# A change to a kernel

A Trainium2 kernel in Tile for eight cores. Each change is traced through the code before it is run; then its result is given, and at the end why.

## The inputs

From the reference program:

~~~python
kernel_name = 'mk_seq_postln_d1_jaxref_r8_30e129'
~~~

The reference program's inputs, by name, type and shape, before any split over the cores:

~~~text
L0_attn_x: bfloat16 [16, 512, 128]
L0_attn_w_qkv: bfloat16 [128, 384]
L0_attn_b_qkv: bfloat16 [384]
L0_attn_w_proj: bfloat16 [128, 128]
L0_attn_b_proj: bfloat16 [128]
L0_ffn_attn_nw: bfloat16 [128]
L0_ffn_attn_nb: bfloat16 [128]
L0_ffn_wg: bfloat16 [128, 8]
L0_ffn_inter_w: bfloat16 [8, 128, 512]
L0_ffn_inter_b: bfloat16 [8, 512]
L0_ffn_output_w: bfloat16 [8, 512, 128]
L0_ffn_output_b: bfloat16 [8, 128]
L0_ffn_res_inter_w: bfloat16 [128, 512]
L0_ffn_res_inter_b: bfloat16 [512]
L0_ffn_res_output_w: bfloat16 [512, 128]
L0_ffn_res_output_b: bfloat16 [128]
L0_ffn_res_coef: bfloat16 [128, 2]
~~~

## The kernel

This version passes the check below.

~~~python
import math
from contextlib import ExitStack, nullcontext
import concourse.tile as tile
from concourse import bass, mybir
from concourse.libnrt import (
    PhysicalAddress,
    get_dma_mask_from_physical,
    logical_to_physical_core_id,
)
F32 = mybir.dt.float32
BF = mybir.dt.bfloat16
F16 = mybir.dt.float16
I32 = mybir.dt.int32
ALU = mybir.AluOpType
AF = mybir.ActivationFunctionType
AX = mybir.AxisListType
NE = 8
NB = 15
ND = NB - NE
SL = NB * 64
CAP = 1024
ISQ = 128.0 ** -0.5
GROUP = [list(range(8))]
def input_shard_spec():
    cores = ("core_a", "core_b", "hbm")
    return {"L0_attn_x": (cores, None, None), "L0_ffn_inter_w": (cores, None, None),
            "L0_ffn_inter_b": (cores, None), "L0_ffn_output_w": (cores, None, None)}
def kernel(tc, ins, outs):
    nc = tc.nc
    V, S, G, PE, SP = nc.vector, nc.scalar, nc.gpsimd, nc.tensor, nc.sync
    out = outs[0]
    x = ins["L0_attn_x"]
    pid = nc.vector.partition_id()
    with ExitStack() as es:
        cp = es.enter_context(tc.tile_pool(name="const", bufs=1))
        wp = es.enter_context(tc.tile_pool(name="work", bufs=2))
        pp = es.enter_context(tc.psum_pool(name="ps", bufs=4))
        def ct(shape, dt, name):
            return cp.tile(shape, dt, name=name)
        def wt(shape, dt, name, bufs=None):
            return wp.tile(shape, dt, name=name)
        def ps(b, shape=(128, 512), dt=F32):
            return pp.tile(list(shape), dt, name=f"ps{b}", bufs=2 if b == "x" else 3)
        cnt_mine = ct([16, NE], F32, "cnt_mine")
        cnt_all = ct([16, 8, NE], F32, "cnt_all")
        recv = ct([128, 8, 2, 512], BF, "recv")
        xb = [ct([128, 4, 128], BF, f"xb{b}") for b in range(2)]
        SP.dma_start(out=xb[0][:], in_=x[0].rearrange("(p j) d -> p j d", j=4))
        wqkv = ct([128, 384], BF, "wqkv")
        S.dma_start(out=wqkv[:], in_=ins["L0_attn_w_qkv"][:, :])
        wpj = ct([128, 128], BF, "wpj")
        S.dma_start(out=wpj[:], in_=ins["L0_attn_w_proj"][:, :])
        bcol = ct([128, 3], BF, "bcol")
        SP.dma_start(out=bcol[:], in_=ins["L0_attn_b_qkv"].rearrange("(c p) -> p c", p=128))
        bprow = ct([1, 128], BF, "bprow")
        S.dma_start(out=bprow[:], in_=ins["L0_attn_b_proj"].rearrange("(o d) -> o d", o=1))
        SP.dma_start(out=xb[1][:], in_=x[1].rearrange("(p j) d -> p j d", j=4))
        ncol = ct([128, 2], BF, "ncol")
        SP.dma_start(out=ncol[:, 0:1], in_=ins["L0_ffn_attn_nw"].rearrange("(p o) -> p o", o=1))
        SP.dma_start(out=ncol[:, 1:2], in_=ins["L0_ffn_attn_nb"].rearrange("(p o) -> p o", o=1))
        w1r = ct([128, 512], BF, "w1r")
        SP.dma_start(out=w1r[:], in_=ins["L0_ffn_inter_w"][0])
        b1 = ct([1, 512], BF, "b1")
        SP.dma_start(out=b1[:], in_=ins["L0_ffn_inter_b"][:, :])
        Wm = ct([128, 1024], BF, "Wm")
        S.dma_start(out=Wm[:, 512:1024].rearrange("p (c m) -> p c m", c=4),
                    in_=ins["L0_ffn_output_w"][0].rearrange("(c p) m -> p c m", p=128))
        W = ct([128, NE, 1024], BF, "W")
        Wf = W[:].rearrange("p e i -> p (e i)")
        wgc = ct([128, 10], BF, "wgc")
        SP.dma_start(out=wgc[:, 0:8], in_=ins["L0_ffn_wg"][:, :])
        SP.dma_start(out=wgc[:, 8:10], in_=ins["L0_ffn_res_coef"][:, :])
        rb1 = ct([1, 512], BF, "rb1")
        SP.dma_start(out=rb1[:], in_=ins["L0_ffn_res_inter_b"].rearrange("(o d) -> o d", o=1))
        rw1r = ct([128, 512], BF, "rw1r")
        SP.dma_start(out=rw1r[:], in_=ins["L0_ffn_res_inter_w"][:, :])
        onesbf = ct([128, 128], BF, "onesbf")
        V.memset(onesbf[:], 1.0)
        identbf = ct([128, 128], BF, "identbf")
        G.affine_select(out=identbf[:], in_=onesbf[:], pattern=[[1, 128]], compare_op=ALU.is_equal,
                        fill=0.0, base=0, channel_multiplier=-1)
        ident32 = ct([128, 128], F32, "ident32")
        V.tensor_copy(ident32[:], identbf[:])
        ident16 = ct([128, 128], F16, "ident16")
        V.tensor_copy(ident16[:], identbf[:])
        ones32 = ct([16, 128], F32, "ones32")
        V.memset(ones32[:], 1.0 / 16.0)
        epsc = ct([128, 3], F32, "epsc")
        V.memset(epsc[:, 0:1], 1e-5)
        V.memset(epsc[:, 1:2], 1e-17)
        V.memset(epsc[:, 2:3], -math.log(2.0))
        avg32 = ct([128, 128], F32, "avg32")
        V.memset(avg32[:], 1.0 / 128.0)
        m64 = ct([128, NE], F32, "m64")
        V.memset(m64[:], -64.0)
        erank = ct([128, NE], F32, "erank")
        G.iota(erank[:], pattern=[[-1, NE]], base=NE, channel_multiplier=0, allow_small_or_imprecise_dtypes=True)
        lstrict = ct([128, 128], BF, "lstrict")
        G.affine_select(out=lstrict[:], in_=onesbf[:], pattern=[[1, 128]], compare_op=ALU.is_gt,
                        fill=0.0, base=0, channel_multiplier=-1)
        lincl = ct([128, 128], BF, "lincl")
        G.affine_select(out=lincl[:], in_=onesbf[:], pattern=[[1, 128]], compare_op=ALU.is_ge,
                        fill=0.0, base=0, channel_multiplier=-1)
        def late_setup():
            with tc.issue_after(state[0]["wgf"].ins):
                G.dma_start(out=rw2[:], in_=ins["L0_ffn_res_output_w"].rearrange("(c p) m -> p c m", p=128))
                G.iota(e64[:], pattern=[[64, NE]], base=0, channel_multiplier=0, allow_small_or_imprecise_dtypes=True)
                G.iota(kend[:], pattern=[[64, ND], [-64, NE]], base=448 - 64, channel_multiplier=0,
                       allow_small_or_imprecise_dtypes=True)
                G.iota(pidx[:], pattern=[[0, 1]], base=0, channel_multiplier=1, allow_small_or_imprecise_dtypes=True)
                G.iota(iota_s[:], pattern=[[1, SL]], base=0, channel_multiplier=0, allow_small_or_imprecise_dtypes=True)
                G.iota(sidx[:], pattern=[[128, 8]], base=0, channel_multiplier=1, allow_small_or_imprecise_dtypes=True)
                G.dma_start(out=rb2[:], in_=ins["L0_ffn_res_output_b"].rearrange("(o d) -> o d", o=1))
                G.dma_start(out=b2[0:8, :], in_=ins["L0_ffn_output_b"][:, :])
                for b in range(2):
                    state[b]["eoT1"] = wt([128, 512], BF, "eoT1")
                    G.memset(state[b]["eoT1"][:, 448:512], 0.0)
                G.memset(mhalf[:], -0.5)
                G.memset(phalf[:], 0.5)
                G.memset(rtab[:, 0:8], 1.0)
                G.memset(rtab[:, 8:16], 0.0)
        rw1 = ct([128, 512], BF, "rw1")
        rw2 = ct([128, 4, 128], BF, "rw2")
        rb2 = ct([1, 128], BF, "rb2")
        rb2b = ct([128, 128], F32, "rb2b")
        b2 = ct([128, 128], BF, "b2")
        V.memset(b2[:], 0.0)
        iota_s = ct([128, SL], F16, "iota_s")
        sidx = ct([128, 8], F32, "sidx")
        kend = ct([128, ND, NE], F32, "kend")
        e64 = ct([128, NE], F32, "e64")
        pidx = ct([128, 1], F32, "pidx")
        mhalf = ct([128, 8], F32, "mhalf")
        phalf = ct([128, 8], F32, "phalf")
        rtab = ct([16, 16], F32, "rtab")
        ncf = ct([128, 2], F32, "ncf")
        nw, nb = ncf[:, 0:1], ncf[:, 1:2]
        dcol = ct([128, 1], F32, "dcol")
        fa = ct([128, 128], BF, "fa")
        avgbf = ct([1, 128], BF, "avgbf")
        V.memset(avgbf[:], 1.0 / 128)
        mv_all = ct([128, 2, 4, 2], F32, "mv_all")
        L_all = ct([128, 2, 4, 10], F32, "L_all")
        m8_all = ct([128, 2, 4], F32, "m8_all")
        wgf = ct([128, 10], F32, "wgf")
        wgn = ct([128, 10], F32, "wgn")
        lb = ct([128, 10], F32, "lb")
        S.preload_act_table_set("natural_log_exp_and_others")
        wT = ct([128, 3, 128], BF, "wT")
        p0 = ps("x", (128, 3, 128), BF)
        for i in range(3):
            PE.transpose(p0[:, i], wqkv[:, i * 128:(i + 1) * 128], identbf[:])
        V.tensor_copy(wT[:], p0[:])
        p1 = ps("x", (128, 512))
        PE.matmul(p1[:, 0:128], lhsT=wT[:, 0], rhs=wT[:, 1], start=True, stop=True)
        PE.matmul(p1[:, 128:256], lhsT=wT[:, 2], rhs=wpj[:], start=True, stop=True)
        mq16 = ct([128, 128], F16, "mq16")
        wvp16 = ct([128, 128], F16, "wvp16")
        cb = ct([128, 1], F32, "cb")
        cvb = ct([128, 128], F32, "cvb")
        V.tensor_copy(mq16[:], p1[:, 0:128])
        S.copy(wvp16[:], p1[:, 128:256])
        p2 = ps("x", (128, 512))
        PE.matmul(p2[:, 256:257], lhsT=wT[:, 1], rhs=bcol[:, 0:1], start=True, stop=True)
        V.tensor_copy(cb[:], p2[:, 256:257])
        PE.matmul(p2[:, 384:512], lhsT=bcol[:, 2:3].to_broadcast([128, 128]), rhs=wpj[:], start=True, stop=False)
        PE.matmul(p2[:, 384:512], lhsT=onesbf[0:1, :], rhs=bprow[:], start=False, stop=True)
        V.tensor_copy(cvb[:], p2[:, 384:512])
        state = [dict(), dict()]
        def scores(b):
            st = state[b]
            xT = wt([128, 512], F16, "xT")
            pt = ps(b, (128, 512), BF)
            for j in range(4):
                PE.transpose(pt[:, j * 128:(j + 1) * 128], xb[b][:, j], identbf[:])
            V.tensor_copy(xT[:], pt[:])
            g16 = wt([128, 512], F16, "g16")
            pg = ps(b)
            PE.matmul(pg[:], lhsT=mq16[:], rhs=xT[:], start=True, stop=True)
            S.activation(g16[:], pg[:], AF.Identity, bias=cb[:])
            v16 = wt([128, 4, 129], F16, "v16")
            V.memset(v16[:, :, 128:129], 1.0)
            nmax = wt([128, 4], BF, "nmax")
            for q in range(4):
                if q == 3 and b == 0:
                    project_v(0, xT, v16, st["pq"][2])
                pq = ps(b)
                with tc.issue_after(state[0]["pq"][2].ins) if b else nullcontext():
                    st.setdefault("pq", []).append(
                        PE.matmul(pq[:], lhsT=g16[:, q * 128:(q + 1) * 128], rhs=xT[:], start=True, stop=True))
                with tc.issue_after(state[0]["last_max"].ins) if b else nullcontext():
                    st["last_max"] = V.tensor_reduce(nmax[:, q:q + 1], pq[:], axis=AX.X, op=ALU.max, negate=True)
            st.update(xT=xT, g16=g16, v16=v16, nmax=nmax)
        def project_v(b, xT, v16, after):
            pv = ps("x", (128, 4, 128))
            with tc.issue_after(after.ins):
                for k in range(4):
                    PE.matmul(pv[:, k], lhsT=xT[:, k * 128:(k + 1) * 128], rhs=wvp16[:], start=True, stop=True)
            S.copy(v16[:, :, 0:128], pv[:])
        def softmax(b):
            st = state[b]
            xT, g16, v16, nmax = st["xT"], st["g16"], st["v16"], st["nmax"]
            pT = wt([128, 4, 512], F16, "pT")
            for k in range(4):
                pk = ps(b)
                h = k - 2
                with tc.issue_after(state[0]["yT_t"][h].ins if b else state[1]["pq"][3].ins) if h + b > 0 and h >= 0 else nullcontext():
                    PE.matmul(pk[:], lhsT=xT[:, k * 128:(k + 1) * 128], rhs=g16[:], start=True, stop=False)
                for q in range(4):
                    st["last_pk"] = PE.matmul(pk[:, q * 128:(q + 1) * 128], lhsT=nmax[:, q:q + 1].to_broadcast([128, 128]),
                                              rhs=identbf[:], start=False, stop=(q == 3))
                with tc.issue_after(state[0]["rr_exp"].ins) if b and h >= 0 else nullcontext():
                    st["last_exp"] = S.activation(pT[:, k], pk[:], AF.Exp, scale=ISQ)
            st["pT"] = pT
        def values(b):
            st = state[b]
            pT, v16, xcv = st["pT"], st["v16"], st["xcv_t"]
            y = wt([128, 4, 128], F32, "y")
            rs = wt([128, 4], F32, "rs")
            bst = wt([128, 4, 6], F32, "bst")
            mv = mv_all[:, b]
            for h in range(2):
                pa = ps(b, (128, 2, 256))
                for i in range(2):
                    j = 2 * h + i
                    for k in range(4):
                        with tc.issue_after(state[0]["yT_t"][1].ins) if b else nullcontext():
                            PE.matmul(pa[:, i, 0:129], lhsT=pT[:, k, j * 128:(j + 1) * 128], rhs=v16[:, k],
                                      start=(k == 0), stop=(k == 3))
                V.reciprocal(rs[:, 2 * h:2 * h + 2], pa[:, :, 128])
                for i in range(2):
                    j = 2 * h + i
                    V.scalar_tensor_tensor(y[:, j], pa[:, i, 0:128], rs[:, j:j + 1], xcv[:, j],
                                           op0=ALU.mult, op1=ALU.add)
                    V.bn_stats(bst[:, j], y[:, j])
                    V.bn_aggr(mv[:, j], bst[:, j])
            st.update(y=y, mv=mv)
        def logits(b):
            st = state[b]
            y, mv = st["y"], st["mv"]
            lv = wt([128, 4], F32, "lv")
            rr = wt([128, 4], F32, "rr")
            if b == 0:
                S.activation(lv[:], mv[:, :, 1], AF.Ln, bias=epsc[:, 1:2])
                st["rr_exp"] = S.activation(rr[:], lv[:], AF.Exp, scale=-0.5)
            else:
                G.tensor_scalar(lv[:], mv[:, :, 1], 1e-17, None, op0=ALU.add)
                G.tensor_tensor(rr[:], lv[:], mhalf[:, 0:4], op=ALU.pow)
            yT = wt([128, 512], F32, "yT")
            st["yT_t"], st["yT_copy"] = [], []
            for h in range(2):
                py = ps(b, (128, 2, 128))
                for i in range(2):
                    t = PE.transpose(py[:, i], y[:, 2 * h + i], ident32[:])
                st["yT_t"].append(t)
                st["yT_copy"].append(S.copy(yT[:, h * 256:(h + 1) * 256], py[:].rearrange("p j t -> p (j t)")))
            pl = ps(b, (128, 4, 10))
            for j in range(4):
                PE.matmul(pl[:, j], lhsT=yT[:, j * 128:(j + 1) * 128], rhs=wgn[:], start=True, stop=True)
            st.update(rr=rr, pl=pl)
        def standardize(b):
            st = state[b]
            mv, y, rr = st["mv"], st["y"], st["rr"]
            nm1 = wt([128, 4], F32, "nm1")
            G.tensor_tensor(nm1[:], mv[:, :, 0], rr[:], op=ALU.mult)
            G.tensor_scalar(nm1[:], nm1[:], -1.0, 1.0, op0=ALU.mult, op1=ALU.add)
            z16 = wt([128, 4, 128], BF, "z16")
            for j in (0, 1):
                with tc.issue_after(state[1]["last_exp"].ins):
                    S.activation(z16[:, j], y[:, j], AF.Identity, bias=nm1[:, j:j + 1], scale=rr[:, j:j + 1])
            for j in (2, 3):
                st["z16_last"] = G.tensor_scalar(z16[:, j], y[:, j], rr[:, j:j + 1], nm1[:, j:j + 1], op0=ALU.mult, op1=ALU.add)
            st["z16"] = z16
        def transpose_z(b):
            st = state[b]
            pz = ps(b, (128, 512), BF)
            for j in range(4):
                PE.transpose(pz[:, j * 128:(j + 1) * 128], st["z16"][:, j], identbf[:])
            aT16 = wt([128, 512], BF, "aT16")
            S.copy(aT16[:], pz[:])
            st["aT16"] = aT16
        def fold_n():
            G.tensor_copy(ncf[:], ncol[:])
            G.tensor_tensor(dcol[:], nb, nw, op=ALU.subtract)
            G.tensor_scalar(dcol[:], dcol[:], 1.0 / 128, None, op0=ALU.mult)
            fa_ = G.tensor_scalar(fa[:], identbf[:], nw, dcol[:], op0=ALU.mult, op1=ALU.add)
            with tc.issue_after(fa_.ins):
                for b in range(2):
                    state[b]["xcv_t"] = wt([128, 4, 128], F32, "xcv")
                    state[b]["xcv"] = G.tensor_tensor(state[b]["xcv_t"][:], xb[b][:],
                                                      cvb[:].unsqueeze(1).to_broadcast([128, 4, 128]), op=ALU.add)
            with tc.issue_after(state[1]["xcv"].ins):
                state[0]["wgf"] = G.tensor_scalar(wgf[:], wgc[:], nw, None, op0=ALU.mult)
        def fold_g():
            pw = ps("x", (128, 2, 10))
            with tc.issue_after(state[0]["last_pk"].ins):
                PE.matmul(pw[:, 0], lhsT=avg32[:], rhs=wgf[:], start=True, stop=True)
                PE.matmul(pw[:, 1], lhsT=ncol[:, 1:2].to_broadcast([128, 128]), rhs=wgc[:], start=True, stop=True)
            with tc.issue_after(state[0]["last_max"].ins):
                V.tensor_tensor(wgn[:], wgf[:], pw[:, 0], op=ALU.subtract)
                V.tensor_copy(lb[:], pw[:, 1])
        def fold_w(dst, w, b, after, after2=None):
            pf = ps("x")
            with tc.issue_after(after.ins):
                PE.matmul(pf[:], lhsT=fa[:], rhs=w, start=True, stop=False)
                PE.matmul(pf[:], lhsT=avgbf[:], rhs=b, start=False, stop=True)
            with tc.issue_after(after2.ins) if after2 else nullcontext():
                S.copy(dst, pf[:])
        def routing(b):
            st = state[b]
            L = L_all[:, b]
            V.tensor_tensor(L, st["pl"][:], st["rr"][:].unsqueeze(2).to_broadcast([128, 4, 10]), op=ALU.mult)
            V.tensor_tensor(L, L, lb[:].unsqueeze(1).to_broadcast([128, 4, 10]), op=ALU.add)
            L8 = L[:, :, 0:8]
            m8 = m8_all[:, b]
            V.tensor_reduce(m8, L8, axis=AX.X, op=ALU.max)
            m8b = m8.unsqueeze(2).to_broadcast([128, 4, 8])
            er = erank[:].unsqueeze(1).to_broadcast([128, 4, 8])
            t1 = wt([128, 4, 8], F32, "t1")
            V.tensor_tensor(t1[:], L8, m8b, op=ALU.is_equal)
            V.tensor_tensor(t1[:], t1[:], er, op=ALU.mult)
            ix = wt([128, 4], F32, "ix")
            V.tensor_reduce(ix[:], t1[:], axis=AX.X, op=ALU.max)
            mask = wt([128, 4, 8], BF, "mask")
            V.tensor_tensor(mask[:], er, ix[:].unsqueeze(2).to_broadcast([128, 4, 8]), op=ALU.is_equal)
            pc = ps(b, (128, 5, 8))
            for ji in range(4):
                PE.matmul(pc[:, 4], lhsT=onesbf[:], rhs=mask[:, ji], start=(ji == 0), stop=(ji == 3))
            for jo in range(4):
                for ji in range(4):
                    st["last_rank"] = PE.matmul(pc[:, jo], lhsT=(lincl if ji < jo else lstrict)[:], rhs=mask[:, ji],
                              start=(ji == 0), stop=(ji == 3))
            loc = pc[:, 0:4]
            em = wt([128, 4], F32, "em")
            V.tensor_scalar(em[:], ix[:], -64.0, 512.0, op0=ALU.mult, op1=ALU.add)
            pad = wt([128, NE], I32, "pad")
            V.tensor_scalar(pad[:], pc[:, 4], -1.0, 63.0, op0=ALU.add, op1=ALU.max)
            V.tensor_scalar(pad[:], pad[:], -64, None, op0=ALU.bitwise_and)
            dd = wt([128, NE + 1], F32, "dd")
            V.memset(dd[:, 0:1], 448.0)
            V.tensor_tensor_scan(dd[:, 1:NE + 1], m64[:], pad[:], 448.0, op0=ALU.add, op1=ALU.add)
            bc = lambda t: t.unsqueeze(1).to_broadcast([128, 4, 8])
            t3 = wt([128, 4, 8], F32, "t3")
            V.tensor_tensor(t3[:], mask[:], loc, op=ALU.mult)
            rank = wt([128, 4], F32, "rank")
            V.tensor_reduce(rank[:], t3[:], axis=AX.X, op=ALU.add)
            t2 = wt([128, 4, 8], F32, "t2")
            V.tensor_tensor(t2[:], mask[:], bc(dd[:, 0:NE]), op=ALU.mult)
            dm = wt([128, 4], F32, "dm")
            V.tensor_reduce(dm[:], t2[:], axis=AX.X, op=ALU.add)
            V.tensor_tensor(em[:], em[:], rank[:], op=ALU.add)
            pos = wt([128, 4], F32, "pos")
            V.scalar_tensor_tensor(pos[:], rank[:], 64.0, dm[:], op0=ALU.is_ge, op1=ALU.mult)
            V.tensor_tensor(pos[:], pos[:], em[:], op=ALU.add)
            pos16 = wt([128, 4], F16, "pos16")
            V.tensor_copy(pos16[:], pos[:])
            cmp = wt([128, ND, NE], F32, "cmp")
            V.tensor_tensor(cmp[:], kend[:], dd[:, 1:NE + 1].unsqueeze(1).to_broadcast([128, ND, NE]), op=ALU.is_ge)
            ebs = wt([128, ND], F32, "ebs")
            V.tensor_reduce(ebs[:], cmp[:], axis=AX.X, op=ALU.add)
            ebi = wt([1, 8], I32, "ebi")
            V.tensor_scalar(ebi[:, 0:ND], ebs[0:1, :], 7.0, None, op0=ALU.min)
            wov = wt([128, ND, 1024], BF, "wov")
            for k in range(ND):
                q = G if b and k < 3 else SP
                reg = q.value_load(ebi[0:1, k:k + 1], min_val=0, max_val=7)
                q.dma_start(out=wov[:, k], in_=Wf[:, bass.ds(reg * 1024, 1024)])
            P = wt([128, 4, SL], BF, "P")
            for lo, hi in ((0, 512), (512, SL)):
                for j in range(4):
                    st["last_P"] = V.tensor_scalar(P[:, j, lo:hi], iota_s[:, lo:hi], pos[:, j:j + 1], None, op0=ALU.is_equal)
            pb = ps(b)
            for j in range(4):
                PE.matmul(pb[:, j * 128:(j + 1) * 128], lhsT=pos16[:, j:j + 1].to_broadcast([128, 128]),
                          rhs=ident16[:], start=True, stop=True)
            posb = wt([128, 512], F16, "posb")
            S.copy(posb[:], pb[:])
            e1 = wt([128, NB], BF, "e1")
            G.tensor_copy(e1[:, 0:8], identbf[:, 0:8])
            G.tensor_scalar(e1[:, 8:NB], ebs[:], 7.0, pidx[:], op0=ALU.min, op1=ALU.is_equal)
            cnt = wt([128, NE], F32, "cnt")
            S.copy(cnt[:], pc[:, 4])
            st.update(mask=mask, cnt=cnt, rank=rank, wov=wov, e1=e1, P=P, posb=posb)
        def gate():
            L = L_all[:].rearrange("p b j e -> p (b j) e")
            mv = mv_all[:].rearrange("p b j t -> p (b j) t")
            m8 = m8_all[:].rearrange("p b j -> p (b j)")
            lv = ct([128, 8], F32, "lv8")
            sd = ct([128, 8], F32, "sd")
            with tc.issue_after(state[1]["z16_last"].ins):
                G.tensor_scalar(lv[:], mv[:, :, 1], 0.25, 0.25e-5, op0=ALU.mult, op1=ALU.add)
                G.tensor_tensor(sd[:], lv[:], phalf[:], op=ALU.pow)
            ef = ct([128, 8], F32, "ef")
            with tc.issue_after(state[1]["z16_last"].ins):
                G.tensor_scalar(ef[:], mv[:, :, 1], 1e-5 / 4, 1e-10 / 4, op0=ALU.mult, op1=ALU.add)
            sub = ct([128, 8, 10], F32, "sub")
            G.tensor_tensor(sub[:, :, 0:8], L[:, :, 0:8], m8.unsqueeze(2).to_broadcast([128, 8, 8]), op=ALU.subtract)
            m2 = ct([128, 8], F32, "m2")
            den = ct([128, 8, 10], F32, "den")
            gs = ct([128, 2, 8], F32, "gs")
            with tc.issue_after(state[1]["last_P"].ins):
                V.tensor_tensor(m2[:], L[:, :, 8], L[:, :, 9], op=ALU.max)
                V.tensor_tensor(sub[:, :, 8:10], L[:, :, 8:10], m2[:].unsqueeze(2).to_broadcast([128, 8, 2]),
                                op=ALU.subtract)
                with tc.issue_after(state[1]["gelu_set"].ins):
                    S.activation(sub[:], sub[:], AF.Tanh, scale=0.5)
                V.tensor_scalar(den[:], sub[:], -1.0, 1.0, op0=ALU.mult, op1=ALU.add)
                V.reciprocal(den[:], den[:])
                V.scalar_tensor_tensor(sub[:], sub[:], 1.0, den[:], op0=ALU.add, op1=ALU.mult)
                V.tensor_reduce(gs[:, 0], sub[:, :, 0:8], axis=AX.X, op=ALU.add)
                V.tensor_reduce(gs[:, 1], sub[:, :, 8:10], axis=AX.X, op=ALU.add)
                V.reciprocal(gs[:], gs[:])
            g1 = ct([128, 2, 8], F32, "g1")
            G.tensor_tensor(g1[:], gs[:], sd[:].unsqueeze(1).to_broadcast([128, 2, 8]), op=ALU.mult)
            c0 = ct([128, 8], F32, "c0")
            G.tensor_tensor(c0[:], sub[:, :, 8], g1[:, 1], op=ALU.mult)
            c1 = ct([128, 8], F32, "c1")
            G.tensor_tensor(c1[:], sub[:, :, 9], g1[:, 1], op=ALU.mult)
            state[1]["pool_last"] = G.tensor_tensor(c1[:], c1[:], gs[:, 0], op=ALU.mult)
            for b in range(2):
                state[b].update(c0=c0[:, 4 * b:4 * b + 4], c1=c1[:, 4 * b:4 * b + 4], ef=ef[:, 4 * b:4 * b + 4])
        def build_c(b):
            st = state[b]
            C = wt([128, 8, 512], BF, "C")
            for s in range(8):
                with tc.issue_after(state[1]["last_P"].ins):
                    V.tensor_scalar(C[:, s], st["posb"][:], sidx[:, s:s + 1], None, op0=ALU.is_equal)
            st["C"] = C
        order = dict(prev=None, cur=None)
        def section(after=None):
            order["prev"] = after or order["cur"]
        def mm(*args, **kw):
            with tc.issue_after(order["prev"].ins) if order["prev"] else nullcontext():
                order["cur"] = PE.matmul(*args, **kw)
            return order["cur"]
        def tr(*args, **kw):
            with tc.issue_after(order["prev"].ins) if order["prev"] else nullcontext():
                order["cur"] = PE.transpose(*args, **kw)
            return order["cur"]
        def gather(b, g):
            section()
            st = state[b]
            if g == 0:
                st["xdT"] = wt([128, SL], BF, "xdT")
            lo, hi = ((0, 512), (512, SL))[g]
            xdT, P = st["xdT"], st["P"]
            px = ps(b)
            for j in range(4):
                mm(px[:, 0:hi - lo], lhsT=st["z16"][:, j], rhs=P[:, j, lo:hi], start=(j == 0), stop=(j == 3))
            if b == 0:
                S.copy(xdT[:, lo:hi], px[:, 0:hi - lo])
            else:
                V.tensor_copy(xdT[:, lo:hi], px[:, 0:hi - lo])
        def expert_bias(b):
            section()
            st = state[b]
            pb2 = ps("x", (128, NB))
            mm(pb2[:], lhsT=b2[:], rhs=st["e1"][:], start=True, stop=True)
            st["b2e"] = wt([128, NB], F32, "b2e")
            S.copy(st["b2e"][:], pb2[:])
        def layer1(b, g):
            section()
            st = state[b]
            k0, k1 = (0, NE) if g == 0 else (NE, NB)
            wsrc = W if g == 0 else st["wov"]
            hT = wt([128, 4, 512], BF, f"hT{g}")
            st["hT", g] = hT
            n = k1 - k0
            for c in range(4):
                ph = ps(b)
                for i in range(n):
                    mm(ph[:, i * 64:(i + 1) * 64], lhsT=wsrc[:, i, c * 128:(c + 1) * 128],
                       rhs=st["xdT"][:, (k0 + i) * 64:(k0 + i + 1) * 64], start=True, stop=True)
                with tc.issue_after(state[1]["gelu_set"].ins):
                    st["last_gelu"] = S.activation(hT[:, c, 0:n * 64], ph[:, 0:n * 64], AF.Gelu_apprx_tanh)
        def layer2(b, g):
            section()
            st = state[b]
            hT = st["hT", g]
            k0, k1 = (0, NE) if g == 0 else (NE, NB)
            n = k1 - k0
            wsrc = W if g == 0 else st["wov"]
            po = ps(b, (128, n, 64))
            for i in range(n):
                for c in range(4):
                    mm(po[:, i], lhsT=wsrc[:, i, 512 + c * 128:640 + c * 128],
                       rhs=hT[:, c, i * 64:(i + 1) * 64], start=(c == 0), stop=(c == 3))
            if g == 0:
                eoT = wt([128, 512], BF, "eoT0")
            else:
                eoT = st["eoT1"]
            st["eoT", g] = eoT
            V.tensor_tensor(eoT[:, 0:n * 64].rearrange("p (k s) -> p k s", s=64), po[:],
                            st["b2e"][:, k0:k1].unsqueeze(2).to_broadcast([128, n, 64]), op=ALU.add)
        def untranspose(b, g):
            section()
            st = state[b]
            eo = wt([128, 4, 128], BF, f"eo{g}")
            st["eo", g] = eo
            pe = ps(b, (128, 4, 128), BF)
            for s in range(4):
                tr(pe[:, s], st["eoT", g][:, s * 128:(s + 1) * 128], identbf[:])
            V.tensor_copy(eo[:], pe[:])
        def resmlp_in(b, cs=range(4)):
            st = state[b]
            if b:
                section()
            if cs[0] == 0:
                st["hr"] = wt([128, 4, 512], BF, "hr")
            hr = st["hr"]
            for c in cs:
                ph = ps("x")
                (mm if b else PE.matmul)(ph[:], lhsT=rw1[:, c * 128:(c + 1) * 128], rhs=st["aT16"][:], start=True, stop=True)
                with tc.issue_after(state[1]["gelu_set"].ins):
                    S.activation(hr[:, c], ph[:], AF.Gelu_apprx_tanh)
        def resmlp_out(b):
            st = state[b]
            hr = st["hr"]
            section()
            pr = ps("x", (128, 4, 128))
            for j in range(4):
                for c in range(4):
                    mm(pr[:, j], lhsT=hr[:, c, j * 128:(j + 1) * 128], rhs=rw2[:, c], start=(c == 0), stop=(c == 3))
            st["pr"] = pr
        def residual(b):
            st = state[b]
            pr = st["pr"]
            t = wt([128, 4, 128], F32, "tmix")
            yc = wt([128, 4, 128], F32, "yc")
            G.tensor_tensor(yc[:], rb2b[:].unsqueeze(1).to_broadcast([128, 4, 128]),
                            st["c0"].unsqueeze(2).to_broadcast([128, 4, 128]), op=ALU.mult)
            G.tensor_tensor(yc[:], yc[:], st["y"][:], op=ALU.add)
            for j in range(4):
                S.activation(t[:, j], pr[:, j], AF.Identity, scale=st["c0"][:, j:j + 1])
                G.tensor_tensor(t[:, j], t[:, j], yc[:, j], op=ALU.add)
            st["t"] = t
        def combine_mm(b, g):
            section()
            st = state[b]
            if g == 0:
                st["pm"] = [ps("x" if b == 0 else 0, (128, 2, 128)) for h in range(2)]
            for j in range(4):
                for s in range(4 * g, 4 * g + 4):
                    mm(st["pm"][j // 2][:, j % 2], lhsT=st["C"][:, s, j * 128:(j + 1) * 128], rhs=st["eo", g][:, s % 4],
                       start=(s == 0 and j % 2 == 0), stop=(s == 7 and j % 2 == 1))
        def combine(b, off):
            st = state[b]
            mask, pm = st["mask"], st["pm"]
            t6 = wt([128, 4, 8], F32, "t6")
            V.tensor_tensor(t6[:], mask[:], off.unsqueeze(1).to_broadcast([128, 4, 8]), op=ALU.mult)
            gl = wt([128, 4], F32, "gl")
            V.tensor_reduce(gl[:], t6[:], axis=AX.X, op=ALU.add)
            V.tensor_tensor(gl[:], gl[:], st["rank"][:], op=ALU.add)
            cm = wt([128, 4], F32, "cm")
            V.scalar_tensor_tensor(cm[:], gl[:], float(CAP), st["c1"], op0=ALU.is_lt, op1=ALU.mult)
            o = wt([128, 4, 128], F32, "o")
            bst = wt([128, 4, 6], F32, "bst2")
            mv = wt([128, 4, 2], F32, "mv2")
            rr = wt([128, 4], F32, "rr2")
            vv = wt([128, 4], F32, "vv2")
            o16 = recv[:, 0, b].rearrange("p (j d) -> p j d", j=4)
            nm = wt([128, 4], F32, "nm2")
            for j0, j1 in ((0, 2), (2, 4)):
                hs = slice(j0, j1)
                for j in range(j0, j1):
                    V.scalar_tensor_tensor(o[:, j], pm[j // 2][:, j % 2], cm[:, j:j + 1], st["t"][:, j],
                                           op0=ALU.mult, op1=ALU.add)
                    V.bn_stats(bst[:, j], o[:, j])
                    V.bn_aggr(mv[:, j], bst[:, j])
                V.tensor_tensor(vv[:, hs], mv[:, hs, 1], st["ef"][:, hs], op=ALU.add)
                if b == 0:
                    G.tensor_tensor(rr[:, hs], vv[:, hs], mhalf[:, 0:2], op=ALU.pow)
                else:
                    if j0 == 0:
                        with tc.issue_after(st["last_gelu"].ins):
                            ln_set = S.preload_act_table_set("natural_log_exp_and_others")
                    with tc.issue_after(ln_set.ins):
                        S.activation(vv[:, hs], vv[:, hs], AF.Ln)
                        S.activation(rr[:, hs], vv[:, hs], AF.Exp, scale=-0.5)
                V.scalar_tensor_tensor(nm[:, hs], mv[:, hs, 0], -1.0, rr[:, hs], op0=ALU.mult, op1=ALU.mult)
                for j in range(j0, j1):
                    if j % 2 == 0 or b == 0:
                        S.activation(o16[:, j], o[:, j], AF.Identity, bias=nm[:, j:j + 1], scale=rr[:, j:j + 1])
                    else:
                        V.tensor_scalar(o16[:, j], o[:, j], mv[:, j, 0:1], rr[:, j:j + 1], op0=ALU.subtract, op1=ALU.mult)
        def send(b, j0, j1, i, cc):
            lo, hi = j0 * 128, j1 * 128
            sem = cc.sems[i]
            for arm in tc.SwitchCoreId([mybir.EngineType.Pool, mybir.EngineType.SP], n=128):
                r = arm.logical % 8
                base = arm.logical - r
                if r == 0:
                    srcs = 0
                    for k in range(1, 8):
                        src = logical_to_physical_core_id(base + k, arm.node_id_4)
                        srcs += get_dma_mask_from_physical(src, int(arm) % 128).bit_count()
                    cc.wait_inc(sem, srcs, acquire=[recv[:, 1:8, b, lo:hi]])
                    SP.dma_start(
                        out=out.rearrange("(r b) (p f) d -> b p r (f d)", b=2, p=128)[b][:, :, lo:hi],
                        in_=recv[:, :, b, lo:hi])
                else:
                    dst = logical_to_physical_core_id(base, arm.node_id_4)
                    pa = PhysicalAddress.from_phys(dst, node_id=arm.node_id_4)
                    cc.remote_dma(recv[:, r, b, lo:hi], recv[:, 0, b, lo:hi], remote_sem=sem, pid=pa.pnc,
                                  routing_id=pa.rid, dma_engine_mask=get_dma_mask_from_physical(int(arm) % 128, dst))
        with tc.collective(replica_groups=GROUP, shared_outs=[cnt_all[:], recv[:], W[:]], sems=6) as cc:
            fold_n()
            late_setup()
            scores(0)
            scores(1)
            softmax(0)
            project_v(1, state[1]["xT"], state[1]["v16"], state[0]["last_pk"])
            fold_w(Wm[:, 0:512], w1r[:], b1[:], state[0]["last_pk"])
            inc = cc.remote_dma_broadcast_einops(W[:], Wm[:], remote_sem=cc.sems[1], repeat="R p f -> S p R f")
            cc.wait_inc(cc.sems[1], inc, acquire=[W[:]])
            fold_g()
            fold_w(rw1[:], rw1r[:], rb1[:], state[0]["last_pk"], state[0]["last_exp"])
            values(0)
            logits(0)
            softmax(1)
            standardize(0)
            transpose_z(0)
            routing(0)
            values(1)
            prb = ps("x", (128, 128))
            PE.matmul(prb[:], lhsT=onesbf[0:1, :], rhs=rb2[:], start=True, stop=True)
            S.copy(rb2b[:], prb[:])
            with tc.issue_after(state[1]["last_exp"].ins), tc.issue_after(state[0]["rr_exp"].ins), \
                    tc.issue_after(state[0]["yT_copy"][1].ins):
                state[1]["gelu_set"] = S.preload_act_table_set("gelu_apprx_tanh_and_others")
            logits(1)
            standardize(1)
            resmlp_in(0)
            transpose_z(1)
            routing(1)
            gate()
            V.tensor_tensor(cnt_mine[:], state[0]["cnt"][0:16, :], state[1]["cnt"][0:16, :], op=ALU.add)
            inc = cc.remote_dma_broadcast_einops(cnt_all[:], cnt_mine[:], remote_sem=cc.sems[0], repeat="R p f -> S p R f")
            cc.wait_inc(cc.sems[0], inc, acquire=[cnt_all[:]])
            gather(0, 0)
            section(state[1]["last_rank"])
            layer1(0, 0)
            gather(0, 1)
            expert_bias(0)
            layer2(0, 0)
            resmlp_in(1, (0, 1))
            gather(1, 0)
            untranspose(0, 0)
            resmlp_in(1, (2, 3))
            layer1(1, 0)
            resmlp_out(0)
            residual(0)
            layer1(0, 1)
            gather(1, 1)
            expert_bias(1)
            build_c(0)
            layer2(1, 0)
            layer1(1, 1)
            layer2(0, 1)
            build_c(1)
            sel = wt([16, 8, NE], F32, "sel")
            V.tensor_tensor(sel[:], cnt_all[:], rtab[:, bass.ds(8 - pid, 8)].unsqueeze(2).to_broadcast([16, 8, NE]), op=ALU.mult)
            pre = wt([16, NE], F32, "pre")
            V.tensor_reduce(pre[:], sel[:].rearrange("p r e -> p e r"), axis=AX.X, op=ALU.add)
            pf = ps("x", (128, NE))
            PE.matmul(pf[:], lhsT=ones32[:], rhs=pre[:], start=True, stop=True)
            off0 = wt([128, NE], F32, "off0")
            V.tensor_copy(off0[:], pf[:])
            off1 = wt([128, NE], F32, "off1")
            V.tensor_tensor(off1[:], off0[:], state[0]["cnt"][:], op=ALU.add)
            layer2(1, 1)
            untranspose(0, 1)
            untranspose(1, 0)
            combine_mm(0, 0)
            combine_mm(0, 1)
            combine(0, off0[:])
            untranspose(1, 1)
            resmlp_out(1)
            residual(1)
            combine_mm(1, 0)
            send(0, 0, 2, 2, cc)
            send(0, 2, 4, 3, cc)
            combine_mm(1, 1)
            combine(1, off1[:])
            send(1, 0, 2, 4, cc)
            send(1, 2, 4, 5, cc)
~~~

## The check

Each version is built for the chip and then run in the instruction-level simulator with its race detector on. The run must end, and the outputs must be finite and agree with the reference within bounds. A version can fail by a data race, a semaphore race, a deadlock, NaN or inf, wrong values, a read of memory that it has not written, or a refusal by the build. The simulator fills memory that was never written with NaN and refuses most reads of bytes that still belong to an earlier tile. Tile gives a tile its slot at its first write; tiles of one tag take their slots in the order in which the code first writes them, while other ready work may be reordered; a deadlock over slots is found when the kernel is built. The race detector takes semaphore waits and drains, with what follows from them, as order. Queue order serves between TensorE's matmuls and transposes, except in the row-tile case below; on another engine it does not order a compute instruction's write after an earlier compute instruction's read, whatever the distance. It also counts as data races, when nothing orders them, two engines on one PSUM bank and 32-partition quadrant, reads included; two matmuls from different row tiles of one tiling mode into one bank and quadrant; and two Pool instructions in which different Q7 cores both read or both write the same 16 partitions, the cores being counted from each operand's start partition. A wait on an engine's compute instruction covers its earlier compute instructions. Most reads of SBUF or PSUM bytes last written under another tensor's name are refused, padding included.

## Change 1, to the kernel above

~~~diff
--- before.py
+++ after.py
@@ -167,6 +167,17 @@
         PE.matmul(p2[:, 384:512], lhsT=onesbf[0:1, :], rhs=bprow[:], start=False, stop=True)
         V.tensor_copy(cvb[:], p2[:, 384:512])
         state = [dict(), dict()]
+        order = dict(prev=None, cur=None)
+        def section(after=None):
+            order["prev"] = after or order["cur"]
+        def mm(*args, **kw):
+            with tc.issue_after(order["prev"].ins) if order["prev"] else nullcontext():
+                order["cur"] = PE.matmul(*args, **kw)
+            return order["cur"]
+        def tr(*args, **kw):
+            with tc.issue_after(order["prev"].ins) if order["prev"] else nullcontext():
+                order["cur"] = PE.transpose(*args, **kw)
+            return order["cur"]
         def scores(b):
             st = state[b]
             xT = wt([128, 512], F16, "xT")
@@ -233,7 +244,7 @@
                     V.scalar_tensor_tensor(y[:, j], pa[:, i, 0:128], rs[:, j:j + 1], xcv[:, j],
                                            op0=ALU.mult, op1=ALU.add)
                     V.bn_stats(bst[:, j], y[:, j])
-                    V.bn_aggr(mv[:, j], bst[:, j])
+                    st["last_aggr"] = V.bn_aggr(mv[:, j], bst[:, j])
             st.update(y=y, mv=mv)
         def logits(b):
             st = state[b]
@@ -324,11 +335,13 @@
             mask = wt([128, 4, 8], BF, "mask")
             V.tensor_tensor(mask[:], er, ix[:].unsqueeze(2).to_broadcast([128, 4, 8]), op=ALU.is_equal)
             pc = ps(b, (128, 5, 8))
+            if b:
+                section()
             for ji in range(4):
-                PE.matmul(pc[:, 4], lhsT=onesbf[:], rhs=mask[:, ji], start=(ji == 0), stop=(ji == 3))
+                (mm if b else PE.matmul)(pc[:, 4], lhsT=onesbf[:], rhs=mask[:, ji], start=(ji == 0), stop=(ji == 3))
             for jo in range(4):
                 for ji in range(4):
-                    st["last_rank"] = PE.matmul(pc[:, jo], lhsT=(lincl if ji < jo else lstrict)[:], rhs=mask[:, ji],
+                    (mm if b else PE.matmul)(pc[:, jo], lhsT=(lincl if ji < jo else lstrict)[:], rhs=mask[:, ji],
                               start=(ji == 0), stop=(ji == 3))
             loc = pc[:, 0:4]
             em = wt([128, 4], F32, "em")
@@ -365,10 +378,6 @@
                 q = G if b and k < 3 else SP
                 reg = q.value_load(ebi[0:1, k:k + 1], min_val=0, max_val=7)
                 q.dma_start(out=wov[:, k], in_=Wf[:, bass.ds(reg * 1024, 1024)])
-            P = wt([128, 4, SL], BF, "P")
-            for lo, hi in ((0, 512), (512, SL)):
-                for j in range(4):
-                    st["last_P"] = V.tensor_scalar(P[:, j, lo:hi], iota_s[:, lo:hi], pos[:, j:j + 1], None, op0=ALU.is_equal)
             pb = ps(b)
             for j in range(4):
                 PE.matmul(pb[:, j * 128:(j + 1) * 128], lhsT=pos16[:, j:j + 1].to_broadcast([128, 128]),
@@ -380,7 +389,14 @@
             G.tensor_scalar(e1[:, 8:NB], ebs[:], 7.0, pidx[:], op0=ALU.min, op1=ALU.is_equal)
             cnt = wt([128, NE], F32, "cnt")
             S.copy(cnt[:], pc[:, 4])
-            st.update(mask=mask, cnt=cnt, rank=rank, wov=wov, e1=e1, P=P, posb=posb)
+            st.update(mask=mask, cnt=cnt, rank=rank, wov=wov, e1=e1, posb=posb, pos=pos, P=wt([128, 4, SL], BF, "P"))
+        def build_p(b, g):
+            st = state[b]
+            lo, hi = ((0, 512), (512, SL))[g]
+            for j in range(4):
+                with tc.issue_after(state[1]["last_aggr"].ins) if g else nullcontext():
+                    st["last_P"] = V.tensor_scalar(st["P"][:, j, lo:hi], iota_s[:, lo:hi], st["pos"][:, j:j + 1], None,
+                                                   op0=ALU.is_equal)
         def gate():
             L = L_all[:].rearrange("p b j e -> p (b j) e")
             mv = mv_all[:].rearrange("p b j t -> p (b j) t")
@@ -426,17 +442,6 @@
                 with tc.issue_after(state[1]["last_P"].ins):
                     V.tensor_scalar(C[:, s], st["posb"][:], sidx[:, s:s + 1], None, op0=ALU.is_equal)
             st["C"] = C
-        order = dict(prev=None, cur=None)
-        def section(after=None):
-            order["prev"] = after or order["cur"]
-        def mm(*args, **kw):
-            with tc.issue_after(order["prev"].ins) if order["prev"] else nullcontext():
-                order["cur"] = PE.matmul(*args, **kw)
-            return order["cur"]
-        def tr(*args, **kw):
-            with tc.issue_after(order["prev"].ins) if order["prev"] else nullcontext():
-                order["cur"] = PE.transpose(*args, **kw)
-            return order["cur"]
         def gather(b, g):
             section()
             st = state[b]
@@ -538,7 +543,7 @@
             section()
             st = state[b]
             if g == 0:
-                st["pm"] = [ps("x" if b == 0 else 0, (128, 2, 128)) for h in range(2)]
+                st["pm"] = [ps(0, (128, 2, 128)) for h in range(2)]
             for j in range(4):
                 for s in range(4 * g, 4 * g + 4):
                     mm(st["pm"][j // 2][:, j % 2], lhsT=st["C"][:, s, j * 128:(j + 1) * 128], rhs=st["eo", g][:, s % 4],
@@ -622,6 +627,7 @@
             transpose_z(0)
             routing(0)
             values(1)
+            build_p(0, 0)
             prb = ps("x", (128, 128))
             PE.matmul(prb[:], lhsT=onesbf[0:1, :], rhs=rb2[:], start=True, stop=True)
             S.copy(rb2b[:], prb[:])
@@ -629,35 +635,34 @@
                     tc.issue_after(state[0]["yT_copy"][1].ins):
                 state[1]["gelu_set"] = S.preload_act_table_set("gelu_apprx_tanh_and_others")
             logits(1)
+            resmlp_in(0)
+            gather(0, 0)
+            layer1(0, 0)
+            build_p(0, 1)
+            gather(0, 1)
             standardize(1)
-            resmlp_in(0)
             transpose_z(1)
             routing(1)
+            build_p(1, 0)
+            build_p(1, 1)
             gate()
             V.tensor_tensor(cnt_mine[:], state[0]["cnt"][0:16, :], state[1]["cnt"][0:16, :], op=ALU.add)
             inc = cc.remote_dma_broadcast_einops(cnt_all[:], cnt_mine[:], remote_sem=cc.sems[0], repeat="R p f -> S p R f")
             cc.wait_inc(cc.sems[0], inc, acquire=[cnt_all[:]])
-            gather(0, 0)
-            section(state[1]["last_rank"])
-            layer1(0, 0)
-            gather(0, 1)
             expert_bias(0)
             layer2(0, 0)
+            untranspose(0, 0)
+            layer1(0, 1)
             resmlp_in(1, (0, 1))
             gather(1, 0)
-            untranspose(0, 0)
             resmlp_in(1, (2, 3))
+            layer2(0, 1)
             layer1(1, 0)
             resmlp_out(0)
             residual(0)
-            layer1(0, 1)
+            untranspose(0, 1)
             gather(1, 1)
             expert_bias(1)
-            build_c(0)
-            layer2(1, 0)
-            layer1(1, 1)
-            layer2(0, 1)
-            build_c(1)
             sel = wt([16, 8, NE], F32, "sel")
             V.tensor_tensor(sel[:], cnt_all[:], rtab[:, bass.ds(8 - pid, 8)].unsqueeze(2).to_broadcast([16, 8, NE]), op=ALU.mult)
             pre = wt([16, NE], F32, "pre")
@@ -668,16 +673,19 @@
             V.tensor_copy(off0[:], pf[:])
             off1 = wt([128, NE], F32, "off1")
             V.tensor_tensor(off1[:], off0[:], state[0]["cnt"][:], op=ALU.add)
-            layer2(1, 1)
-            untranspose(0, 1)
-            untranspose(1, 0)
+            build_c(0)
             combine_mm(0, 0)
             combine_mm(0, 1)
             combine(0, off0[:])
-            untranspose(1, 1)
+            layer1(1, 1)
+            layer2(1, 0)
+            untranspose(1, 0)
             resmlp_out(1)
             residual(1)
+            build_c(1)
+            layer2(1, 1)
             combine_mm(1, 0)
+            untranspose(1, 1)
             send(0, 0, 2, 2, cc)
             send(0, 2, 4, 3, cc)
             combine_mm(1, 1)
~~~

### Trace

1. Hunks, in order.
- `order`, `section`, `mm`, `tr` move up, before `scores`; no buffer changes.
- `values`: the last `bn_aggr` is kept as `st["last_aggr"]`.
- `routing`: for b=1 a `section()` is opened and the 20 rank matmuls into `pc` go through `mm`; `last_rank` disappears.
- `routing`: the eight `P` writes leave; tile `P` is only named in `st.update`, and `pos` is saved.
- `build_p(b, g)` is new; it writes `P[:, j, lo:hi]` on Vector.
- The old helper block is removed.
- `combine_mm`: `pm` of b=0 moves from tag `psx` to `ps0`.
- Main body: `resmlp_in(0)`, `gather(0,0)`, `layer1(0,0)`, `gather(0,1)` now precede `standardize(1)`; the tail is reordered.

2. Names at trace time. `gather(0,0)` calls `section()` with `cur=None`, so `prev=None` and `mm` takes `nullcontext()`. `routing(0)` skips `section`. `routing(1)` runs after `gather(0,1)`, so `prev` is that gather's last matmul. `build_p(0,0)` has g=0 and needs no `last_aggr`; `build_p(0,1)` comes after `values(1)`, which sets `state[1]["last_aggr"]`. `gate()` and `build_c` read `state[1]["last_P"]`, set by `build_p(1,1)` just before `gate()`. The only user of `last_rank`, `section(state[1]["last_rank"])`, is deleted as well. `gelu_set` is stored before `resmlp_in(0)` and `layer1(0,0)`. No missing key is left.

3. `P`: is every byte written before `gather` reads it? g=0 writes columns 0:512 for j=0..3, g=1 writes 512:960. `gather(0,0)` reads 0:512 after `build_p(0,0)`; `gather(0,1)` reads 512:960 after `build_p(0,1)`; both halves of `P` for b=1 are built before `gather(1,0)`. The tag has two slots and two tiles, so neither waits for a release. Input `pos` also has two slots for two tiles and stays allocated until its last accessor. The operands are unchanged: F16 `iota_s`, an F32 `[128,1]` scalar, BF output. Tile derives the waits between Vector and TensorE from these accesses.

4. The moved consumers in the body.
- `layer1(0,0)` needs `W` (acquired after the broadcast, far above) and `xdT` 0:512 from `gather(0,0)`.
- `layer2(0,0)` needs `b2e` from `expert_bias(0)`, directly above it.
- `layer1(0,1)` needs `xdT` 512:960 and `wov`, from `gather(0,1)` and `routing(0)`.
- `layer2(0,1)` follows it; `untranspose(0,1)` follows that and reads `eoT1`, whose columns 448:512 come from the memset in `late_setup`.
- `combine_mm(0,0)` needs `C` and `eo,0`: `build_c(0)` and `untranspose(0,0)` stand above. `combine_mm(0,1)` needs `eo,1`, above.
- `layer1(1,1)` needs `gather(1,1)`; `layer2(1,0)` needs `hT,0` and `expert_bias(1)`; both are above.
- `combine_mm(1,0)` reads `eo,0` of b=1, written by `untranspose(1,0)`; `combine_mm(1,1)` reads `eo,1`, written by `untranspose(1,1)` before it.
- `off0` and `off1` are computed before `combine(0, off0[:])`.
Every read has its writer earlier under the same name.

5. Do the PSUM tags deadlock? Banks: `ps0` 3, `ps1` 3, `psx` 2, total 8. A cycle needs a tile whose last reader depends on a later tile of the same tag, so the long-held tiles matter.
- `ps0` from `routing(0)`: `pc`, `pb`, `px`, four `ph`, `px`, `po`, `pe`, four `ph`, `po`, `pe`, two `pm` (b=0), two `pm` (b=1). Each `ph` is freed by its Gelu, each `px`, `po`, `pe` by one copy or add.
- The two `pm` of b=0 hold two slots; the first `pm` of b=1 takes the third, the second waits for `combine(0)`. That reads `off0`, `c1`, `t`, `ef`, none of which needs a later `ps0` tile. It closes at `combine(0, off0[:])`, traced before `combine_mm(1, 0)`.
- `pm` of b=1 is held through to `combine(1)`, with no later `ps0` tile.

6. `ps1`: `pl` of `logits(1)` is held until the first Vector multiply in `routing(1)`. In between only `pz` is taken, so two of three slots. That multiply needs `pl` and `rr`, not the new TensorE section. Then come `pc`, `pb`, `px`, four `ph`, `px`, four `ph`, `po`, `pe`, `po`, `pe`; `layer1(1,1)` precedes `layer2(1,0)`, but `hT0` and `hT1` are separate SBUF tags of two slots each. No slot is held over a later one.

7. `psx`: `prb`, four `ph` of `resmlp_in(0)`, `pb2`, four `ph` of `resmlp_in(1)`, `pr`, `pb2`, `pf`, `pr`. The first `pr` needs `c0` from `gate()`, all of whose inputs come from `routing(1)` and earlier. `pf` needs `cnt_all`. Moving `pm` away leaves this tag less crowded.

8. Can the new chain block across cores? `routing(1)` rank matmuls now follow `gather(0,1)`, which follows `layer1(0,0)`, which waits for `W` from all cores. Each core sends `Wm` after `fold_w`, which needs nothing of `gather(0,1)` or `routing(1)`. The count broadcast, after `routing(1)`, is therefore behind the `W` exchange on every core, and nothing in the `W` exchange waits for counts. `build_p(0,1)` waits on `last_aggr` of `values(1)`, which does not need `routing(1)`. No cycle arises.

9. Accumulation flags. In `combine_mm`, `start=(s == 0 and j % 2 == 0)` clears the whole bank once; j odd then overwrites where bits are clear, as the Trainium skill's PSUM page states. Each `pm[h]` sits alone in its bank, so the `ps0` move alters no flags. Between `combine_mm(1,0)` and `(1,1)` only `untranspose(1,1)` runs in order, into a `ps1` bank. Could its transpose clear `pm`'s bits? It clears only its own bank's bits, and two live tiles never share one.

10. ACT tables. `ln_set` follows `st["last_gelu"]` of `layer1(1,1)`. Is a Gelu left behind it? `resmlp_in(1)` and `layer1(0,1)` precede it in code and in the `mm` chain, and their results feed the residual and `combine(0)`. The printed code has no explicit edge between those Gelus and the preload; the likely schedule runs them earlier, and `Ln` itself needs `t` of b=1, hence all of `hr`.

11. Weighing. The riskiest new access is the `ps0` slot of `pm` for b=1, closed by `combine(0, off0[:])` standing before `combine_mm(1, 0)`; next is `gather(0,1)` reading `P`, closed by `build_p(0, 1)`. Values are computed by the same arithmetic. The forecast is a pass, with a small remaining risk of a slot cycle found in the build.

Verdict before the run: it passes the check (chance of passing: 83 in 100).

### Result

The version passed the check.

## Why change 1 passed

A near version deadlocked:

~~~text
concourse.bass_interp.DeadlockException: Deadlock detected!
Tile psx_1179 (needed by I-1180, InstMatmult from kernel.py::674) is waiting for a slot of tag 'psx' (without tag= or offset=, a tile's tag is its name) of pool 'ps' (bufs=2); all of that tag's slots are held by psx_1141, psx_1142.
If the tiles on a line above must be live at the same time, raise bufs= for their tag or give some of them another tag.
Core 0, ins I-1182, InstTensorCopy from kernel.py::676 deadlocked waiting for instruction I-1180, InstMatmult from kernel.py::674 to complete in instruction I-1182
[cut]
~~~

From that version to this one:

~~~diff
--- before.py
+++ after.py
@@ -544,5 +544,5 @@
             st = state[b]
             if g == 0:
-                st["pm"] = [ps("x" if b == 0 else 0, (128, 2, 128)) for h in range(2)]
+                st["pm"] = [ps(0, (128, 2, 128)) for h in range(2)]
             for j in range(4):
                 for s in range(4 * g, 4 * g + 4):
@@ -664,7 +664,4 @@
             gather(1, 1)
             expert_bias(1)
-            build_c(0)
-            combine_mm(0, 0)
-            combine_mm(0, 1)
             sel = wt([16, 8, NE], F32, "sel")
             V.tensor_tensor(sel[:], cnt_all[:], rtab[:, bass.ds(8 - pid, 8)].unsqueeze(2).to_broadcast([16, 8, NE]), op=ALU.mult)
@@ -677,4 +674,7 @@
             off1 = wt([128, NE], F32, "off1")
             V.tensor_tensor(off1[:], off0[:], state[0]["cnt"][:], op=ALU.add)
+            build_c(0)
+            combine_mm(0, 0)
+            combine_mm(0, 1)
             combine(0, off0[:])
             layer1(1, 1)
~~~

The easiest place to break is the loop through `pm`, `pf` and `off0`. `combine(0, off0[:])` is what frees `pm` of b=0, and it reads `off0`, which is copied out of `pf = ps("x", (128, NE))`. `pf` is a `psx` tile, and that tag has two slots.

In the near version `combine_mm(0, 0)` stood before the `off0` block and took both `pm` tiles from `psx`. The message says `psx_1179`, needed by matmul I-1180, waits while `psx_1141` and `psx_1142` hold all slots. Counted from the hunk headers above, line 674 of the near version is the `pf` matmul, so I-1180 is that matmul and `psx_1179` is `pf`; line 676 is `V.tensor_copy(off0[:], pf[:])`, which is I-1182. The two holders are the `pm` pair: they are the `psx` tiles taken just before `pf`, and the only ones there whose release waits for `off0`. `pm` waited for `combine`, `combine` for `off0`, `off0` for `pf`, and `pf` for a slot.

This version breaks the loop twice. `st["pm"] = [ps(0, (128, 2, 128)) for h in range(2)]` puts `pm` in the three-slot `ps0` tag. The `off0` block now also precedes `combine_mm(0, 0)`, so even with `pm` in `psx`, `pf` would take its slot before `pm`. By the code either alone would seem to cut this loop; not run.

The rule is that a slot is given at first write, in code order within a tag, and freed only after the tile's last accessor. The first two parts come from the stated check; the last fits the message, in which tiles still to be read hold every slot and keep `pf` waiting.

On a chip. No chip run of this version is shown, and a pass in the simulator leaves that open.

The trace in hindsight. The forecast was right. Steps 5 and 7, with step 4's "`off0` and `off1` are computed before `combine(0, off0[:])`", carry it. Step 7 saw only that moving `pm` leaves `psx` "less crowded" and did not name the loop `pm`, `off0`, `pf`; step 11 put the main risk on `pm` of b=1 instead, so the real cause was reached in part.

Step 6 is false: "No slot is held over a later one." Its own text has `pl` held while `pz` is taken, and `pc` is held past `pb` until `S.copy(cnt[:], pc[:, 4])`. Three slots absorb both.

The run settles step 11's remaining doubt about a slot cycle. Step 10 rested on a "likely schedule"; the values agreed in the simulator.

To carry over. When tiles of a pool tag are held across a reordered block, check whether the instruction that frees them needs a value passing through a later tile of the same tag, and count that tag's slots at that point.
